# Two-layer attention tower with smoothed input, gated expert and int8 feed-forward

A Trainium2 kernel in raw Bass, and a series of changes to it. Each change is traced through the code, then its result is given.

Each of the 8 passes of a hardware loop takes one batch element through input smoothing, two attention layers and two feed-forward stages, with `sp` moving data, `pe` multiplying and transposing, `act` and `dve` emptying PSUM, and `pool` masking and helping with norms and rotary sums. Two PSUM slots are shared by most products: `USES` numbers every use, `take` lets `pe` fill use k once use k - 2 is done, `filled` and `consumed` count into `full` and `done`. Scores go through two further banks, `st`, and the value sums through `acc`. Order between engines comes only from semaphores: a `Signal` holds a semaphore and its increments per pass, and `need` waits for the pass number times that count plus n.

## The inputs

The reference program's inputs, by name, type and shape:

~~~text
x: float32 [8, 128, 750]
L0_tok_W: float32 [256, 128]
L0_tok_b: float32 [256]
L0_attn_Wqvk: float32 [256, 768]
L0_attn_Wo: float32 [256, 256]
L0_ffn_Wg: float32 [8, 256]
L0_ffn_ln_scale: float32 [8, 256]
L0_ffn_ln_bias: float32 [8, 256]
L0_ffn_W1: float32 [8, 256, 64]
L0_ffn_b1: float32 [8, 64]
L0_ffn_W2: float32 [8, 64, 256]
L0_ffn_b2: float32 [8, 256]
L1_attn_Wqkv: float32 [768, 256]
L1_attn_Wo: float32 [256, 256]
L1_ffn_rhs: float32 [256, 256]
~~~

## The kernel

This version passes the check below. Parts that the changes do not touch are left out, as marked.

~~~python
from contextlib import ExitStack
import numpy as np
import concourse.bass as bass
from concourse import mybir
F32 = mybir.dt.float32
BF16 = mybir.dt.bfloat16
ALU = mybir.AluOpType
ACT = mybir.ActivationFunctionType
AX = mybir.AxisListType
B, C_IN, T = 8, 128, 750
D, H, DH = 256, 16, 16
E, HID = 8, 64
TB = 125
NT = T // TB
HALF = T // 2
KC = D // 128
GH = 4
NG = H // GH
HPC = 128 // DH
ALPHA = 0.1
EPS = 1e-5
MAGIC = 1.5 * 2.0 ** 23
INT8_MAX = 127.0
NEG = -1e30
Q_PARTS = (0, 0, 1, 1, 0, 2)
K_PARTS = (0, 1, 0, 1, 2, 0)
NSTRIP = len(Q_PARTS)
KROWS = NSTRIP * DH
SROWS = KROWS + 3
MAX_UNITS = ([(0, 0, 4), (1, 0, 4)] + [(i, j, 2) for i in (2, 3) for j in (0, 2)]
             + [(i, j, 1) for i in (4, 5) for j in range(4)])
CHUNKS = [
# ... lines 33 to 39 left out
NCH = len(CHUNKS)
WIDTH = [sum(q1 - q0 for _, q0, q1, _ in ch) for ch in CHUNKS]
DIAGONAL = [0, None, (0, 375), 0, 0, 0]
NMASKED = sum(d is not None for d in DIAGONAL) * GH
CUT = 500
RING = 3
LEAD = 7
LAYERS = 2
NORMS = 5
# ... lines 49 to 67 left out
ORDER = attention_order()
def slot_uses():
    uses = [("tok", n) for n in range(3)]
    def turned(what):
        return [(what, c) for c in range(KC)]
# ... lines 73 to 93 left out
USES = {key: k for k, key in enumerate(slot_uses())}
PER_SLOT = ((len(USES) + 1) // 2, len(USES) // 2)
def tower(nc, x, W, b, Wqvk, Wo0, Wg, ln_scale, ln_bias, W1, b1, W2, b2, Wqkv, Wo1, rhs,
          ident, causal, cosines, sines, pick, out):
    ctx = ExitStack()
    with ctx:
        def sb(name, shape, dt=F32):
            return ctx.enter_context(nc.sbuf_tensor(name, shape, dt))
        def sem(name):
            return ctx.enter_context(nc.semaphore(name))
# ... lines 104 to 106 left out
        def early_weight(rows, *dims):
            n = int(np.prod(dims))
            v = probs_raw[0:rows, early[0]:early[0] + n]
            early[0] += n
            letters = "abcd"[:len(dims)]
            names = {c: d for c, d in zip(letters, dims)}
            return v.rearrange(f"p ({' '.join(letters)}) -> p {' '.join(letters)}", **names) if len(dims) > 1 else v
        pickf = early_weight(32, 4, 128)
        w_tok = early_weight(128, KC, 128)
# ... lines 116 to 184 left out
        mkt = sb("mkt", [32, NT, TB], BF16)
        am = sb("am", [TB, 3, NT])
        qb = sb("qb", [TB, NT, D], BF16)
        qbt = sb("qbt", [128, KC, T], BF16)
        slot = [ctx.enter_context(nc.psum_tensor(f"slot{i}", [128, 2, 512], F32)) for i in range(2)]
        st = [ctx.enter_context(nc.psum_tensor(f"st{i}", [128, 512], F32)) for i in range(2)]
        acc = ctx.enter_context(nc.psum_tensor("acc", [128, 2, 512], F32))
        slotb = [s[:].bitcast(BF16) for s in slot]
        stb = [s[:].bitcast(BF16) for s in st]
        class Signal:
            def __init__(self, name, per):
                self.sem, self.per, self.name = sem(name), per, name
        turn = {}
        def need(eng, signal, n):
            eng.wait_ge(signal.sem, turn[eng] * signal.per + n)
            if eng in stands_apart:
                stand_apart(eng)
        stands_apart = []
        def stand_apart(eng):
            eng.sem_inc(s_waited, 1)
        full = [Signal(f"slot{i}_full", PER_SLOT[i]) for i in range(2)]
        done = [Signal(f"slot{i}_done", PER_SLOT[i]) for i in range(2)]
        s_weights = sem("weights_loaded")
        s_setup = {n: sem(f"setup_{n}") for n in ("pool", "act", "dve", "pe", "b2", "side")}
# ... lines 209 to 223 left out
        s_ms = Signal("shift_parts", LAYERS * NG * 4)
        s_mrow = [Signal(f"shift_row{i}", LAYERS * (NG // 2) * 3 * 16) for i in range(2)]
        s_scores = Signal("scores_ready", LAYERS * NG * NCH * GH)
        s_exp = Signal("exp_done", LAYERS * NG * NCH * GH)
        s_masked = Signal("masked", LAYERS * NG * NMASKED)
        s_pv = Signal("values_summed", LAYERS * NG * NCH)
        s_osb = Signal("sums_copied", LAYERS * NG)
        s_rden = Signal("denominators", LAYERS * NG)
        s_qr = Signal("rotary_done", NT)
        s_gate = Signal("gate_steps", 5)
        s_mk = Signal("gate_masks", 2)
        s_amax = Signal("quant_scale", 3)
        s_quant = Signal("quant_steps", NT + 2)
        s_out = Signal("result_ready", 1)
        s_stored = Signal("stored", 16)
        def await_done(eng, *keys, free=None):
            at = {}
            for k in [USES[key] for key in keys] + ([] if free is None else [USES[free] - 2]):
                at[k % 2] = max(at.get(k % 2, 0), k // 2 + 1)
            for i, n in at.items():
                need(eng, done[i], n)
        def take(eng, key, *results):
            await_done(eng, *results, free=key)
            return slot[USES[key] % 2]
        def filled(ins, key):
            ins.then_inc(full[USES[key] % 2].sem, 1)
        def await_full(eng, key):
            k = USES[key]
            need(eng, full[k % 2], k // 2 + 1)
            return slot[k % 2]
        def consumed(ins, key):
            ins.then_inc(done[USES[key] % 2].sem, 1)
# ... lines 256 to 271 left out
        for c in range(KC):
            weights.append((w_1[:, c], W1.rearrange("e (c p) h -> c p e h", p=128)[c]))
        for c in range(4):
            weights.append((b_1[:, c:c + 1], b1.rearrange("(c e) h -> c (e h)", e=2)[c].rearrange("(p a) -> p a", a=1)))
        n_weights = 16 * len(weights)
        s_waited = sem("waited")
        block = ctx.enter_context(nc.Block())
        @block.sync
        def _(sp):
            for dst, src in weights:
                sp.dma_start(dst, src).then_inc(s_weights, 16)
            sp.wait_ge(s_setup["dve"], 11)
            sp.wait_ge(s_setup["pool"], 5)
            for p in range(3):
                sp.dma_start(b_2s[p * E:(p + 1) * E, :], b_2p[:, p, :]).then_inc(s_setup["b2"], 16)
            xv = x
            ov = out.rearrange("b (t p) d -> b p t d", p=TB)
            stands_apart.append(sp)
            with sp.Fori(0, B) as i:
                turn[sp] = i
                need(sp, s_ends, 0)
                need(sp, s_scan, 0)
                sp.dma_start(xin[:], xv[bass.ds(i, 1)].rearrange("a c t -> (a c) t")).then_inc(s_x.sem, 16)
                for layer in range(LAYERS):
                    for w in range(2):
                        dst = (qp, kp)[w]
                        if layer:
                            need(sp, s_pv, NG * NCH)
                        else:
                            need(sp, s_pv, 0)
                        need(sp, s_lowq, (layer * 2 + w + 1) * KC)
                        for strip, part in enumerate((Q_PARTS, K_PARTS)[w]):
                            for h in range(HPC):
                                sp.dma_start(
                                    dst[strip * DH:(strip + 1) * DH, h::HPC, :],
                                    parts[h * DH:(h + 1) * DH, w, part, :, :],
                                ).then_inc(s_packed.sem, 16)
                    for g in range(NG):
                        await_done(sp, ("att", layer, "shift", g))
                        for p in range(3):
                            n = GH * NT
                            sp.dma_start(
                                qp[KROWS + p:KROWS + p + 1, g * GH:(g + 1) * GH, :],
                                mt[p * n:(p + 1) * n, g % 2, :],
                            ).then_inc(s_mrow[g % 2].sem, 16)
                need(sp, s_out, 1)
                sp.dma_start(ov[bass.ds(i, 1)].rearrange("a p t d -> p (a t) d"), res[:]).then_inc(s_stored.sem, 16)
            sp.wait_ge(s_stored.sem, B * 16)
        @block.tensor
        def _(pe):
            mm = nc.tensor.matmul
            def setup():
                pe.wait_ge(s_weights, n_weights)
                pe.wait_ge(s_setup["pool"], 7)
                a = slot[0]
                for c in range(KC):
                    last = nc.tensor.transpose(a[:, 0, c * 128:(c + 1) * 128], w_tok[:, c, :], identf[:])
# ... lines 329 to 368 left out
                    last = mm(acc[0:TB, 1, c * 128:(c + 1) * 128], ones[:], r_diag[:, c, :], start=True, stop=True)
                last.then_inc(s_setup["pe"], 1)
                pe.wait_ge(s_setup["dve"], 12)
                pe.wait_ge(s_setup["act"], 8)
                pe.wait_ge(s_setup["b2"], 48)
            def turned(key, src, norm):
                for c in range(KC):
                    s = take(pe, (key, c))
                    for t in range(NT):
                        if c == 0:
                            need(pe, s_norm, norm * NT + t + 1)
                        last = nc.tensor.transpose(s[:, t // 3, t % 3 * TB:t % 3 * TB + TB],
                                                   src[:, t, c * 128:(c + 1) * 128], identf[0:TB, 0:TB])
                    filled(last, (key, c))
            def attention(layer):
                heads = layer * NG * NCH * GH
                sent = [0, 0]
                def max_unit(g, u):
                    i, h0, nh = MAX_UNITS[u]
                    key = ("att", layer, "max", g, u)
                    s = take(pe, key)
                    n = (i + 1) * TB
                    for j in range(nh):
                        h = g * GH + h0 + j
                        q = qp[0:KROWS, h, i * TB:(i + 1) * TB]
                        if nh == 4:
                            per = 4 if i == 0 else 2
                            pieces = [(j // per, j % per * n, 0, n)]
                        elif nh == 2:
                            pieces = [(j, 0, 0, n)]
# ... lines 399 to 401 left out
                        for bank, col, k0, k1 in pieces:
                            diag = k1 == n
                            last = mm(s[0:TB, bank, col:col + k1 - k0], q, kp[0:KROWS, h, k0:k1],
                                      start=True, stop=not diag, skip_group_check=True)
                            if diag:
                                at = col + n - TB - k0
# ... lines 408 to 410 left out
                def shift(g):
                    key = ("att", layer, "shift", g)
                    s = take(pe, key)
                    need(pe, s_ms, (layer * NG + g + 1) * 4)
                    n = 3 * GH * NT
                    filled(nc.tensor.transpose(slotb[USES[key] % 2][0:n, 0, 0:TB],
                                               ms[:, g % 2, :, :].rearrange("p a b -> p (a b)"),
                                               identb[0:TB, 0:TB]), key)
                def scores(g, c):
                    for j in range(GH):
                        n = heads + (g * NCH + c) * GH + j
                        h = g * GH + j
                        if n >= 2:
                            need(pe, s_exp, n - 1)
                        else:
                            need(pe, s_exp, 0)
                        for kb, q0, q1, col in CHUNKS[c]:
                            last = mm(st[n % 2][0:TB, col:col + q1 - q0], kp[:, h, kb * TB:(kb + 1) * TB],
                                      qp[:, h, q0:q1], start=True, stop=True, skip_group_check=True)
                        last.then_inc(s_scores.sem, 1)
                def values(g, c):
                    chunk = (layer * NG + g) * NCH + c
                    if DIAGONAL[c] is None:
                        need(pe, s_exp, (chunk + 1) * GH)
                    else:
                        before = sum(d is not None for d in DIAGONAL[:c + 1]) * GH
                        need(pe, s_masked, (layer * NG + g) * NMASKED + before)
                    if g == 0 and c == 0:
                        await_done(pe, ("v", layer, 0), ("v", layer, 1))
                    if c == 0:
                        need(pe, s_osb, layer * NG + g)
                    for kb, q0, q1, col in CHUNKS[c]:
                        for a, z in ((q0, min(q1, CUT)), (max(q0, CUT), q1)):
                            if a >= z:
                                continue
                            bank = a >= CUT
                            for j in range(GH):
                                ring = chunk % RING * GH + j
# ... lines 449 to 453 left out
                def turn_sums(g):
                    key = ("att", layer, "turn", g)
                    s = take(pe, key)
                    need(pe, s_osb, layer * NG + g + 1)
                    for t in range(NT):
                        last = nc.tensor.transpose(s[0:TB, t // 3, t % 3 * 128:t % 3 * 128 + 128],
                                                   os_[:, t * TB:(t + 1) * TB], identf[:])
                    filled(last, key)
                need(pe, s_packed, (layer + 1) * 2 * NSTRIP * HPC * 16)
                late = None
                for o in ORDER:
                    if o[0] == "max":
                        max_unit(o[1], o[2])
                    elif o[0] == "shift":
                        shift(o[1])
                    elif o[0] == "turn":
                        if o[1] == NG - 1:
                            values(*late)
                            late = None
                        turn_sums(o[1])
                    else:
                        g, c = o[1], o[2]
                        if c == 0:
                            need(pe, s_mrow[g % 2], (layer * (NG // 2) + g // 2 + 1) * 48)
                        scores(g, c)
                        if late is not None:
                            values(*late)
                        late = (g, c)
            def project(layer, w_o):
                for c in range(KC):
                    key = (("ao", layer), c)
                    s = take(pe, key, ("att", layer, "turn", NG - 1))
                    for t in range(NT):
                        last = nc.tensor.transpose(s[:, t // 3, t % 3 * TB:t % 3 * TB + TB],
                                                   xn[:, t, c * 128:(c + 1) * 128], identf[0:TB, 0:TB])
                    filled(last, key)
                by_blocks([("wo", layer, n) for n in range(2)], both(("ao", layer)), xt, lambda c: w_o[:, c, :], KC)
            def both(key):
                return [(key, c) for c in range(KC)]
            def by_blocks(keys, after, lhs, rhs_of, nk, more=None):
                for n, key in enumerate(keys):
                    s = take(pe, key, *after)
                    for j in range(3):
                        t = n * 3 + j
                        o = s[0:TB, j // 2, j % 2 * D:j % 2 * D + D]
                        for c in range(nk):
                            last = mm(o, lhs[:, c, t * TB:(t + 1) * TB], rhs_of(c), start=(c == 0),
                                      stop=(c == nk - 1 and more is None))
                        if more is not None:
                            last = mm(o, more[0][:, t, :], more[1], start=False, stop=True)
                    filled(last, key)
            def features_by(key, after, weight, extra=None):
                s = take(pe, key, *after)
                for half in range(2):
                    for c in range(KC):
                        last = mm(s[:, half, 0:HALF], weight(c), xt[:, c, half * HALF:(half + 1) * HALF],
                                  start=(c == 0), stop=(c == KC - 1 and extra is None))
                    if extra is not None:
                        last = mm(s[:, half, 0:HALF], extra,
                                  mkt[:, half * 3:half * 3 + 3, :].rearrange("p a b -> p (a b)"), start=False, stop=True)
                filled(last, key)
            setup()
            with pe.Fori(0, B) as i:
                turn[pe] = i
                need(pe, s_ewma, 1)
                for n in range(3):
                    s = take(pe, ("tok", n))
                    for j in range(2):
                        t = n * 2 + j
                        last = mm(s[0:TB, j, 0:D], fwd[:, t * TB:(t + 1) * TB], wt_tok[:], start=True, stop=True)
                    filled(last, ("tok", n))
                turned(("xt", 1), xn, 0)
                for w in range(2):
# ... lines 527 to 532 left out
                turned(("xt", 2), xn, 1)
                s = take(pe, ("logit",), *both(("xt", 2)))
                for t in range(NT):
                    for c in range(KC):
# ... lines 537 to 539 left out
                turned(("xt", 3), xh, 2)
                s = take(pe, ("mask",))
                need(pe, s_mk, 2)
                for t in range(NT):
# ... lines 544 to 546 left out
                for m in range(4):
                    features_by(("w1", m), [("mask",), *both(("xt", 3))], lambda k, m=m: w_1s[:, k, m * 128:(m + 1) * 128], pickb[:, m, :])
                by_blocks([("w2", n) for n in range(2)], [("w1", m) for m in range(4)], ghid, lambda c: w_2[:, c, :], 4, (mkt, b_2s[:]))
                turned(("xt", 4), xn, 3)
                for n in range(3):
                    s = take(pe, ("qktok", n), *both(("xt", 4)))
                    for j in range(2):
                        t = n * 2 + j
# ... lines 555 to 559 left out
                for w in range(2):
                    for c in range(KC):
                        s = take(pe, ("qk", 1, w, c))
                        for t in range(NT):
                            need(pe, s_qr, t + 1)
# ... lines 565 to 570 left out
                key = ("xt", 5, "q")
                s = take(pe, key)
                need(pe, s_quant, NT + 2)
                for c in range(KC):
# ... lines 575 to 580 left out
        def _(act):
            def copy(o, i):
                return nc.scalar.activation(o, i, ACT.Copy)
# ... lines 584 to 601 left out
            def copy_turned(key):
                for c in range(KC):
                    s = await_full(act, (key, c))
                    consumed(copy(xt[:, c, :].rearrange("p (a n) -> p a n", a=2), s[:, :, 0:HALF]), (key, c))
            def copy_v(layer):
                for n in range(2):
                    s = await_full(act, ("v", layer, n))
                    copy(va[:, n * 3:n * 3 + 2, :, 0:DH],
                         s[0:TB, 0, :].rearrange("p (t h d) -> p t h d", t=2, h=H))
                    consumed(copy(va[:, n * 3 + 2, :, 0:DH],
                                  s[0:TB, 1, 0:D].rearrange("p (h d) -> p h d", h=H)), ("v", layer, n))
            def high_parts(layer):
                for w in range(2):
                    for c in range(KC):
                        s = await_full(act, ("qk", layer, w, c))
                        need(act, s_packed, layer * 2 * NSTRIP * HPC * 16)
                        copy(parts[:, w, 0, c, :].rearrange("p (a n) -> p a n", a=2), s[:, :, 0:HALF])\
                            .then_inc(s_high.sem, 1)
            def attention(layer):
                scale = 1.0 / 16.0 if layer == 0 else 0.25
                for o in ORDER:
                    if o[0] == "shift":
                        key = ("att", layer) + o
                        g = o[1]
                        await_full(act, key)
                        need(act, s_mrow[g % 2], (layer * (NG // 2) + g // 2) * 48)
                        consumed(copy(mt[:, g % 2, :], slotb[USES[key] % 2][0:3 * GH * NT, 0, 0:TB]), key)
                    elif o[0] == "chunk":
                        g, c = o[1], o[2]
                        chunk = (layer * NG + g) * NCH + c
                        for j in range(GH):
                            n = chunk * GH + j
                            need(act, s_scores, n + 1)
                            need(act, s_pv, max(chunk - RING + 1, 0))
                            nc.scalar.activation(probs[:, chunk % RING * GH + j, 0:WIDTH[c]],
                                                 st[n % 2][0:TB, 0:WIDTH[c]], ACT.Exp, scale=scale)\
                                .then_inc(s_exp.sem, 1)
                        if c == 0 and g > 0:
                            copy_sums(layer, g - 1)
                copy_sums(layer, NG - 1)
            def copy_sums(layer, g):
                need(act, s_pv, (layer * NG + g + 1) * NCH)
                if g > 0:
                    await_full(act, ("att", layer, "turn", g - 1))
                copy(os_[:, 0:CUT], acc[:, 0, 0:CUT])
                copy(os_[:, CUT:T], acc[:, 1, 0:T - CUT]).then_inc(s_osb.sem, 1)
# ... lines 648 to 680 left out
        def _(pool):
            def setup():
                g = nc.gpsimd
                g.memset(decay[:], 1.0 - ALPHA).then_inc(s_setup["pool"], 1)
                g.memset(ones[:], 1.0).then_inc(s_setup["pool"], 1)
                g.memset(neghalf[:], -0.5).then_inc(s_setup["pool"], 1)
                g.memset(va[:], 0.0).then_inc(s_setup["pool"], 1)
                g.memset(b_2s[:], 0.0).then_inc(s_setup["pool"], 1)
                pool.wait_ge(s_setup["pool"], 5)
                g.memset(va[:, :, :, DH:DH + 1], 1.0).then_inc(s_setup["pool"], 1)
                for e in range(E):
                    last = g.memset(rank[:, e:e + 1], float(E - e))
                last.then_inc(s_setup["pool"], 1)
            def norm(n):
                need(pool, s_mv, n + 1)
                nc.gpsimd.tensor_scalar(veps[:], mv[:, :, 1], EPS, None, ALU.add).then_inc(s_veps.sem, 1)
                need(pool, s_veps, n + 1)
                nc.gpsimd.tensor_tensor(rstd[:], veps[:], neghalf[:], ALU.pow).then_inc(s_rstd.sem, 1)
            def low_parts(layer):
                for w in range(2):
                    for c in range(KC):
                        n = (layer * 2 + w) * KC + c
                        need(pool, s_mid, n + 1)
                        need(pool, s_packed, layer * 2 * NSTRIP * HPC * 16)
                        nc.gpsimd.tensor_tensor(parts[:, w, 2, c, :], rest[:, n % 2, :], parts[:, w, 1, c, :],
                                                ALU.subtract).then_inc(s_lowq.sem, 1)
            def attention(layer):
                for g in range(NG):
                    for c in range(NCH):
                        if DIAGONAL[c] is None:
                            continue
                        chunk = (layer * NG + g) * NCH + c
                        for j in range(GH):
                            need(pool, s_exp, chunk * GH + j + 1)
                            p = probs[:, chunk % RING * GH + j, :]
                            if c == 2:
                                v, pattern = p[:, 0:500].rearrange("p (a n) -> p a n", a=4)[:, 0::3, :], [[0, 2], [1, TB]]
                            else:
                                v, pattern = p[:, 0:TB], [[1, TB]]
                            nc.gpsimd.affine_select(out=v, in_=v, compare_op=ALU.is_ge, fill=0.0, base=0,
                                                    pattern=pattern, channel_multiplier=-1).then_inc(s_masked.sem, 1)
            setup()
            stands_apart.append(pool)
            with pool.Fori(0, B) as i:
                turn[pool] = i
                norm(0)
                low_parts(0)
                attention(0)
                norm(1)
                norm(2)
                norm(3)
                for t in range(NT):
                    if t % 2 == 0:
                        await_done(pool, ("qktok", t // 2))
                    nc.gpsimd.tensor_tensor(qr[:, t, :], qr[:, t, :], rot[:, t % 2, :], ALU.add).then_inc(s_qr.sem, 1)
                low_parts(1)
                attention(1)
                norm(4)
        @block.vector
        def _(dve):
            v = nc.vector
            def setup():
# ... lines 743 to 750 left out
                src = st[1][:].rearrange("p (c n) -> p c n", c=KC)
                v.tensor_reduce(r_abs[:, 0, :], src, AX.X, ALU.max, apply_absolute_value=True).then_inc(n, 1)
                dve.wait_ge(n, 4)
                v.tensor_scalar(r_abs[:, 1, :], r_abs[:, 0, :], 1e-12, 1.0 / INT8_MAX, ALU.max, ALU.mult).then_inc(n, 1)
                dve.wait_ge(n, 5)
                v.reciprocal(r_abs[:, 2, :], r_abs[:, 1, :]).then_inc(n, 1)
# ... lines 757 to 761 left out
                dve.wait_ge(n, 7)
                v.tensor_scalar(rhs_t[:], rhs_t[:], -INT8_MAX, MAGIC, ALU.max, ALU.add).then_inc(s_b2c, 1)
                dve.wait_ge(s_b2c, 1)
                v.tensor_scalar(rq_t[:], rhs_t[:], MAGIC, None, ALU.subtract).then_inc(n, 1)
                v.tensor_copy(b_2p[:, 0, :], b_2[:]).then_inc(s_b2c, 1)
                dve.wait_ge(s_b2c, 2)
# ... lines 768 to 773 left out
                for c in range(KC):
                    for e in range(E):
                        v.tensor_scalar(w_1s[:, c, e * HID:(e + 1) * HID], w_1[:, c, e, :],
                                        lnt[:, 0, c, e:e + 1], None, ALU.mult)
                v.tensor_tensor(b_1[:], b_1[:], b_1e[:], ALU.add).then_inc(n, 1)
                dve.wait_ge(s_setup["act"], 8)
                dve.wait_ge(s_setup["pool"], 7)
            def norm(n, src, dst, ready=None):
                for t in range(NT):
                    if ready is not None:
                        ready(t)
                    last = v.bn_stats(stats[:, t, :], src[:, t, :])
                last.then_inc(s_stats.sem, 1)
                need(dve, s_stats, n + 1)
                stand_apart(dve)
                for t in range(NT):
                    last = v.bn_aggr(mv[:, t, :], stats[:, t, :])
                last.then_inc(s_mv.sem, 1)
                need(dve, s_rstd, n + 1)
                for t in range(NT):
                    v.tensor_scalar(dst[:, t, :], src[:, t, :], mv[:, t, 0:1], rstd[:, t:t + 1],
                                    ALU.subtract, ALU.mult).then_inc(s_norm.sem, 1)
            def add_slots(keys, extra=None):
                for n, key in enumerate(keys):
                    s = await_full(dve, key)
                    a, z = res[:, n * 3:n * 3 + 2, :], res[:, n * 3 + 2, :]
                    v.tensor_tensor(a, s[0:TB, 0, :].rearrange("p (t d) -> p t d", t=2), a, ALU.add)
                    consumed(v.tensor_tensor(z, s[0:TB, 1, 0:D], z, ALU.add), key)
            def lower_parts(layer):
                for w in range(2):
                    for c in range(KC):
                        n = (layer * 2 + w) * KC + c
                        key = ("qk", layer, w, c)
                        s = await_full(dve, key)
                        need(dve, s_high, n + 1)
                        if n >= 2:
                            need(dve, s_lowq, n - 1)
                        else:
                            need(dve, s_lowq, 0)
                        two = "p (a n) -> p a n"
                        consumed(v.tensor_tensor(rest[:, n % 2, :].rearrange(two, a=2), s[:, :, 0:HALF],
                                                 parts[:, w, 0, c, :].rearrange(two, a=2), ALU.subtract), key)
                        await_done(dve, key)
                        v.tensor_copy(parts[:, w, 1, c, :], rest[:, n % 2, :]).then_inc(s_mid.sem, 1)
            def attention(layer):
                for o in ORDER:
                    key = ("att", layer) + o
                    if o[0] == "max":
                        g, u = o[1], o[2]
                        i, h0, nh = MAX_UNITS[u]
                        s = await_full(dve, key)
                        n = (i + 1) * TB
                        if i == 0:
                            src = s[0:TB, 0, 0:4 * n].rearrange("p (h t) -> p h t", h=4)
                        elif i == 1:
                            src = s[0:TB, :, 0:2 * n].rearrange("p b (h t) -> p b h t", h=2)
                        else:
                            src = s[0:TB, :, 0:(n if nh == 2 else -(-n // 2))]
                        consumed(v.tensor_reduce(mx[:, g % 2, h0:h0 + nh, i], src,
                                                 AX.XY if nh == 1 else AX.X, ALU.max), key)
                        if u == len(MAX_UNITS) - 1:
                            split_maxima(layer, g)
                    elif o[0] == "turn":
                        g = o[1]
                        n = layer * NG + g
                        s = await_full(dve, key)
                        if g > 0:
                            await_done(dve, ("att", layer, "turn", g - 1))
                        sv = s[0:TB, :, 0:384].rearrange("p b (t h f) -> p b t h f", t=3, h=GH)
                        for bk in range(2):
                            last = v.reciprocal(rden[:, 3 * bk:3 * bk + 3, :], sv[:, bk, :, :, DH])
                        last.then_inc(s_rden.sem, 1)
                        need(dve, s_rden, n + 1)
                        for bk in range(2):
                            last = v.tensor_tensor(
                                xn[:, 3 * bk:3 * bk + 3, g * 64:(g + 1) * 64].rearrange("p t (h d) -> p t h d", h=GH),
                                sv[:, bk, :, :, 0:DH],
                                rden[:, 3 * bk:3 * bk + 3, :].unsqueeze(3).broadcast_to([TB, 3, GH, DH]), ALU.mult)
                        consumed(last, key)
            def split_maxima(layer, g):
                base = (layer * NG + g) * 4
                await_done(dve, ("att", layer, "max", g, len(MAX_UNITS) - 1))
                m = mx[:, g % 2].rearrange("p h i -> p (h i)")
                v.tensor_scalar(ms[:, g % 2, 0, :], m, -1.0, None, ALU.mult).then_inc(s_ms.sem, 1)
                need(dve, s_ms, base + 1)
                v.scalar_tensor_tensor(out=mr[:], in0=m, scalar=-1.0, in1=ms[:, g % 2, 0, :],
                                       op0=ALU.mult, op1=ALU.subtract).then_inc(s_ms.sem, 1)
                need(dve, s_ms, base + 2)
                v.tensor_copy(ms[:, g % 2, 1, :], mr[:]).then_inc(s_ms.sem, 1)
                need(dve, s_ms, base + 3)
                v.tensor_tensor(ms[:, g % 2, 2, :], mr[:], ms[:, g % 2, 1, :], ALU.subtract).then_inc(s_ms.sem, 1)
            setup()
            with dve.Fori(0, B) as i:
                turn[dve] = i
                need(dve, s_x, 16)
                v.tensor_scalar(xs[:], xin[:], ALPHA, None, ALU.mult).then_inc(s_xs.sem, 1)
                need(dve, s_xs, 1)
                v.tensor_tensor_scan(fwd[:, 1:T], decay[:, 1:T], xs[:, 1:T], xin[:, 0:1],
                                     ALU.mult, ALU.add).then_inc(s_scan.sem, 1)
                v.tensor_tensor_scan(bwd[:, 0:T - 1][:, ::-1], decay[:, 1:T], xs[:, 0:T - 1][:, ::-1],
                                     xin[:, T - 1:T], ALU.mult, ALU.add).then_inc(s_scan.sem, 1)
                need(dve, s_scan, 2)
                need(dve, s_ends, 2)
                v.tensor_tensor(fwd[:], fwd[:], bwd[:], ALU.add).then_inc(s_ewma.sem, 1)
                need(dve, s_stored, 0)
                for n in range(3):
                    s = await_full(dve, ("tok", n))
                    consumed(v.tensor_tensor(res[:, 2 * n:2 * n + 2, :], s[0:TB, :, 0:D],
                                             b_tok[:].unsqueeze(1).broadcast_to([TB, 2, D]), ALU.add), ("tok", n))
                await_done(dve, ("tok", 2))
                norm(0, res, xn)
                lower_parts(0)
                attention(0)
                add_slots([("wo", 0, n) for n in range(2)])
                await_done(dve, ("wo", 0, 1))
                norm(1, res, xn)
                norm(2, xn, xh, lambda t: need(dve, s_norm, NT + t + 1))
                s = await_full(dve, ("logit",))
                consumed(v.tensor_copy(lg[:], s[0:TB, 0, 0:NT * E].rearrange("p (t e) -> p t e", t=NT)), ("logit",))
                await_done(dve, ("logit",))
                v.tensor_reduce(lgm[:, 0, :], lg[:], AX.X, ALU.max).then_inc(s_gate.sem, 1)
                need(dve, s_gate, 1)
                v.tensor_tensor(sel[:], lg[:], lgm[:, 0, :].unsqueeze(2).broadcast_to([TB, NT, E]), ALU.is_equal)\
                    .then_inc(s_gate.sem, 1)
                need(dve, s_gate, 2)
                v.tensor_tensor(sel[:], sel[:], rank[:].unsqueeze(1).broadcast_to([TB, NT, E]), ALU.mult).then_inc(s_gate.sem, 1)
                need(dve, s_gate, 3)
                v.tensor_reduce(lgm[:, 1, :], sel[:], AX.X, ALU.max).then_inc(s_gate.sem, 1)
                need(dve, s_gate, 4)
                v.tensor_tensor(sel[:], sel[:], lgm[:, 1, :].unsqueeze(2).broadcast_to([TB, NT, E]), ALU.is_equal)\
                    .then_inc(s_gate.sem, 1)
                need(dve, s_gate, 5)
                for r in range(3):
                    last = v.tensor_copy(mk[:, :, r * E:(r + 1) * E], sel[:])
                last.then_inc(s_mk.sem, 1)
                v.tensor_scalar(mk[:, :, 3 * E:4 * E], sel[:], -NEG, NEG, ALU.mult, ALU.add).then_inc(s_mk.sem, 1)
                add_slots([("w2", n) for n in range(2)])
                await_done(dve, ("w2", 1))
                norm(3, res, xn)
                for n in range(3):
                    key = ("qktok", n)
                    s = await_full(dve, key)
                    need(dve, s_qr, 2 * n)
                    for j in range(2):
                        t = 2 * n + j
                        v.tensor_tensor(qr[:, t, :].rearrange("p (h d) -> p h d", d=DH),
                                        s[0:TB, j, :].rearrange("p (h d) -> p h d", d=DH),
                                        cos_sb[:, t, :].unsqueeze(1).broadcast_to([TB, 2 * H, DH]), ALU.mult)
                        pairs = "p (h f two) -> p h f two"
                        last = v.tensor_tensor(
                            rot[:, j, :].rearrange(pairs, f=DH // 2, two=2),
                            s[0:TB, j, :].rearrange(pairs, f=DH // 2, two=2)[:, :, :, ::-1],
                            sin_sb[:, t, :].rearrange("p (f two) -> p f two", two=2).unsqueeze(1)
                            .broadcast_to([TB, 2 * H, DH // 2, 2]), ALU.mult)
                    consumed(last, key)
                lower_parts(1)
                attention(1)
                add_slots([("wo", 1, n) for n in range(2)])
                await_done(dve, ("wo", 1, 1))
                norm(4, res, xn)
                need(dve, s_norm, NORMS * NT)
                v.tensor_reduce(am[:, 0, :], xn[:], AX.X, ALU.max, apply_absolute_value=True).then_inc(s_amax.sem, 1)
                need(dve, s_amax, 1)
                v.tensor_scalar(am[:, 1, :], am[:, 0, :], 1e-12, 1.0 / INT8_MAX, ALU.max, ALU.mult).then_inc(s_amax.sem, 1)
                need(dve, s_amax, 2)
                v.reciprocal(am[:, 2, :], am[:, 1, :]).then_inc(s_amax.sem, 1)
                need(dve, s_amax, 3)
                for t in range(NT):
                    v.tensor_scalar(xh[:, t, :], xn[:, t, :], am[:, 2, t:t + 1], INT8_MAX, ALU.mult, ALU.min)\
                        .then_inc(s_quant.sem, 1)
                need(dve, s_quant, NT)
                v.tensor_scalar(xh[:], xh[:], -INT8_MAX, MAGIC, ALU.max, ALU.add).then_inc(s_quant.sem, 1)
                need(dve, s_quant, NT + 1)
                v.tensor_scalar(qb[:], xh[:], MAGIC, None, ALU.subtract).then_inc(s_quant.sem, 1)
                for n in range(2):
                    key = ("ffn", n)
                    s = await_full(dve, key)
                    for j in range(3):
                        t = n * 3 + j
                        last = v.scalar_tensor_tensor(out=xh[:, t, :], in0=s[0:TB, j // 2, j % 2 * D:j % 2 * D + D],
                                                      scalar=am[:, 1, t:t + 1], in1=r_scale[:],
                                                      op0=ALU.mult, op1=ALU.mult)
                    consumed(last, key)
                await_done(dve, ("ffn", 1))
                v.tensor_tensor(res[:], res[:], xh[:], ALU.add).then_inc(s_out.sem, 1)
_IN = ['x', 'L0_tok_W', 'L0_tok_b', 'L0_attn_Wqvk', 'L0_attn_Wo', 'L0_ffn_Wg', 'L0_ffn_ln_scale', 'L0_ffn_ln_bias',
       'L0_ffn_W1', 'L0_ffn_b1', 'L0_ffn_W2', 'L0_ffn_b2', 'L1_attn_Wqkv', 'L1_attn_Wo', 'L1_ffn_rhs']
def _tables():
    pos = np.arange(T, dtype=np.float32)
    freqs = np.exp(np.float32(-np.log(10000.0)) * np.arange(0, DH, 2, dtype=np.float32) / np.float32(DH))
    angles = np.repeat(pos[:, None] * freqs.astype(np.float32)[None, :], 2, axis=-1)
    sign = np.tile(np.array([-1.0, 1.0], np.float32), DH // 2)
    causal = np.where(np.arange(TB)[None, :] > np.arange(TB)[:, None], np.float32(NEG), np.float32(0.0))
    pick = np.zeros((32, 4, 128), np.float32)
    for e in range(E):
# ... lines 969 to 974 left out
def kernel(**inputs):
    import concourse.bacc as _bacc
    from concourse.bass_utils import run_bass_kernel_spmd as _run
    nc = _bacc.Bacc("TRN2", target_bir_lowering=False, num_devices=1)
    arrays = {f"in_{n}": np.ascontiguousarray(inputs[n]) for n in _IN}
    arrays |= {f"table_{n}": a for n, a in _tables().items()}
    args = [nc.dram_tensor(n, a.shape, mybir.dt.from_np(a.dtype), kind="ExternalInput").ap() for n, a in arrays.items()]
    out = nc.dram_tensor("out", (B, T, D), F32, kind="ExternalOutput").ap()
    tower(nc, *args, out)
    r = _run(nc, [arrays], core_ids=[0])
    return r.results[0]["out"]
~~~

## The check

Each version is built for the chip and then run in the instruction-level simulator with its race detector on. The run must end, and the outputs must be finite and agree with the reference within bounds. A version can fail by a data race (a PSUM bank conflict among them), a semaphore race, a deadlock, NaN or inf, wrong values, a read of memory that it has not written, or a refusal by the build. The simulator fills memory that was never written with NaN and refuses most reads of bytes that still belong to an earlier tile.

## Change 1, to the kernel above

~~~diff
--- before.py
+++ after.py
@@ -191,12 +191,14 @@
         acc = ctx.enter_context(nc.psum_tensor("acc", [128, 2, 512], F32))
         slotb = [s[:].bitcast(BF16) for s in slot]
         stb = [s[:].bitcast(BF16) for s in st]
+        signals = []
         class Signal:
             def __init__(self, name, per):
-                self.sem, self.per, self.name = sem(name), per, name
+                self.sem, self.per = sem(name), per
+                signals.append(self)
         turn = {}
         def need(eng, signal, n):
-            eng.wait_ge(signal.sem, turn[eng] * signal.per + n)
+            eng.wait_ge(signal.sem, turn[eng] * signal.per + (n + 1))
             if eng in stands_apart:
                 stand_apart(eng)
         stands_apart = []
@@ -280,6 +282,8 @@
         def _(sp):
             for dst, src in weights:
                 sp.dma_start(dst, src).then_inc(s_weights, 16)
+            for signal in signals:
+                sp.sem_inc(signal.sem, 1)
             sp.wait_ge(s_setup["dve"], 11)
             sp.wait_ge(s_setup["pool"], 5)
             for p in range(3):
@@ -316,7 +320,7 @@
                             ).then_inc(s_mrow[g % 2].sem, 16)
                 need(sp, s_out, 1)
                 sp.dma_start(ov[bass.ds(i, 1)].rearrange("a p t d -> p (a t) d"), res[:]).then_inc(s_stored.sem, 16)
-            sp.wait_ge(s_stored.sem, B * 16)
+            sp.wait_ge(s_stored.sem, B * 16 + 1)
         @block.tensor
         def _(pe):
             mm = nc.tensor.matmul
~~~

The change has `sp` raise the semaphore of every `Signal` by one at start, makes `need` and the last wait on `s_stored` ask for one more, and drops the `name` field. Two things are to be checked: whether every wait on a `Signal` semaphore allows for the extra one, and whether `sp`'s increments can share semaphores with other engines and DMAs without a race.

The printed waits on a `Signal` go through `need`, directly or by `await_done` and `await_full`, and it now asks for `turn[eng] * signal.per + (n + 1)`. One goes past it: `sp.wait_ge(s_stored.sem, B * 16 + 1)`, where 8 stores of 16 and the extra one make 129. `s_weights` and the `s_setup` entries are plain semaphores, and their waits keep their counts. Every constructor call ends in `signals.append(self)`, ahead of `block`, so each shifted wait has a shifted semaphore.

`sp` runs the increments with no wait in front of them and before its `Fori`. Its DMAs on `s_x`, `s_packed`, `s_mrow` and `s_stored` are issued later, so these semaphores rest at 1 + 16m, and the waits ask for just such values, whole DMAs. The vector engine enters its loop through `need(dve, s_x, 16)`, a wait for 17 that the load behind the increments meets. A semaphore is a sum: a missing extra one could lengthen a wait but never let it through early; whether the sharing races rests on order, and here `sp`'s increments stand ahead of the load for which the vector engine's loop waits.

Verdict: it passes the check.

Result: the version passed the check.

## Change 2, to the kernel above

~~~diff
--- before.py
+++ after.py
@@ -230,10 +230,11 @@
         s_osb = Signal("sums_copied", LAYERS * NG)
         s_rden = Signal("denominators", LAYERS * NG)
         s_qr = Signal("rotary_done", NT)
-        s_gate = Signal("gate_steps", 5)
+        s_gate = Signal("gate_steps", 6)
         s_mk = Signal("gate_masks", 2)
         s_amax = Signal("quant_scale", 3)
         s_quant = Signal("quant_steps", NT + 2)
+        s_y = Signal("ffn_product", 3)
         s_out = Signal("result_ready", 1)
         s_stored = Signal("stored", 16)
         def await_done(eng, *keys, free=None):
~~~

The change raises the per-pass count of `s_gate` from 5 to 6 and declares a new `Signal`, `s_y`, with a per-pass count of 3. Two things are to be checked: whether `s_gate` is incremented in each pass of the loop as often as its declared count says, and whether the semaphore that `s_y` allocates can be had and left without increments or waits.

Five vector instructions per pass carry `.then_inc(s_gate.sem, 1)`: the reduce into `lgm[:, 0, :]`, the first `ALU.is_equal`, the product with `rank`, the reduce into `lgm[:, 1, :]` and the second `ALU.is_equal`. After each stands `need(dve, s_gate, n)` with n from 1 to 5. In pass 0 the base is 0, the five waits are met one by one, and the semaphore ends at 5.

In pass 1 the base is `turn[eng] * signal.per`, now 6. The reduce into `lgm[:, 0, :]` brings the semaphore from 5 to 6, and `need(dve, s_gate, 1)` asks for 7. The increment that would make it 7 sits on the `ALU.is_equal` behind this very wait, in the same queue. The vector engine waits for its own later instruction, and `pe`, waiting for `s_mk`, stops behind it.

`s_y` takes one of the 256 semaphores on the core, of which some are reserved. No printed line uses its name, and the diff adds neither an increment nor a `need` for it, so its count of 3 holds nobody. The gate steps alone stop the kernel.

Verdict: it deadlocks.

Result: the version deadlocked.

~~~text
DeadlockException: Deadlock detected!
simulate(): machine quiescent with 19 timeline(s) still parked — deadlock:
  Core 0: DVE waits for an instruction of its own.
  The program has branches, so an instruction said to be still to come may never run.
  Core 0: DVE is stuck at I-6089 (TensorTensor, kernel.py:897): gate_steps (Sem136) is 6 and must be >= 7. DVE I-6083 (TensorReduce, kernel.py:895) adds 1 on each pass of its loop, and DVE is stuck in that loop at I-6089; 4 more instructions would add to it
~~~

## Change 3, to the kernel above

This one passes the check and is taken as given; a later change starts from it.

~~~diff
--- before.py
+++ after.py
@@ -853,6 +853,7 @@
             def split_maxima(layer, g):
                 base = (layer * NG + g) * 4
                 await_done(dve, ("att", layer, "max", g, len(MAX_UNITS) - 1))
+                await_done(dve, ("att", layer, "max", g, len(MAX_UNITS) - 2))
                 m = mx[:, g % 2].rearrange("p h i -> p (h i)")
                 v.tensor_scalar(ms[:, g % 2, 0, :], m, -1.0, None, ALU.mult).then_inc(s_ms.sem, 1)
                 need(dve, s_ms, base + 1)
@@ -880,12 +881,14 @@
                     s = await_full(dve, ("tok", n))
                     consumed(v.tensor_tensor(res[:, 2 * n:2 * n + 2, :], s[0:TB, :, 0:D],
                                              b_tok[:].unsqueeze(1).broadcast_to([TB, 2, D]), ALU.add), ("tok", n))
-                await_done(dve, ("tok", 2))
+                for n in range(3):
+                    await_done(dve, ("tok", n))
                 norm(0, res, xn)
                 lower_parts(0)
                 attention(0)
                 add_slots([("wo", 0, n) for n in range(2)])
-                await_done(dve, ("wo", 0, 1))
+                for n in range(2):
+                    await_done(dve, ("wo", 0, n))
                 norm(1, res, xn)
                 norm(2, xn, xh, lambda t: need(dve, s_norm, NT + t + 1))
                 s = await_full(dve, ("logit",))
@@ -908,7 +911,8 @@
                 last.then_inc(s_mk.sem, 1)
                 v.tensor_scalar(mk[:, :, 3 * E:4 * E], sel[:], -NEG, NEG, ALU.mult, ALU.add).then_inc(s_mk.sem, 1)
                 add_slots([("w2", n) for n in range(2)])
-                await_done(dve, ("w2", 1))
+                for n in range(2):
+                    await_done(dve, ("w2", n))
                 norm(3, res, xn)
                 for n in range(3):
                     key = ("qktok", n)
@@ -929,7 +933,8 @@
                 lower_parts(1)
                 attention(1)
                 add_slots([("wo", 1, n) for n in range(2)])
-                await_done(dve, ("wo", 1, 1))
+                for n in range(2):
+                    await_done(dve, ("wo", 1, n))
                 norm(4, res, xn)
                 need(dve, s_norm, NORMS * NT)
                 v.tensor_reduce(am[:, 0, :], xn[:], AX.X, ALU.max, apply_absolute_value=True).then_inc(s_amax.sem, 1)
@@ -954,7 +959,8 @@
                                                       scalar=am[:, 1, t:t + 1], in1=r_scale[:],
                                                       op0=ALU.mult, op1=ALU.mult)
                     consumed(last, key)
-                await_done(dve, ("ffn", 1))
+                for n in range(2):
+                    await_done(dve, ("ffn", n))
                 v.tensor_tensor(res[:], res[:], xh[:], ALU.add).then_inc(s_out.sem, 1)
 _IN = ['x', 'L0_tok_W', 'L0_tok_b', 'L0_attn_Wqvk', 'L0_attn_Wo', 'L0_ffn_Wg', 'L0_ffn_ln_scale', 'L0_ffn_ln_bias',
        'L0_ffn_W1', 'L0_ffn_b1', 'L0_ffn_W2', 'L0_ffn_b2', 'L1_attn_Wqkv', 'L1_attn_Wo', 'L1_ffn_rhs']
~~~

## Change 4, on top of change 3

~~~diff
--- before.py
+++ after.py
@@ -853,7 +853,6 @@
             def split_maxima(layer, g):
                 base = (layer * NG + g) * 4
                 await_done(dve, ("att", layer, "max", g, len(MAX_UNITS) - 1))
-                await_done(dve, ("att", layer, "max", g, len(MAX_UNITS) - 2))
                 m = mx[:, g % 2].rearrange("p h i -> p (h i)")
                 v.tensor_scalar(ms[:, g % 2, 0, :], m, -1.0, None, ALU.mult).then_inc(s_ms.sem, 1)
                 need(dve, s_ms, base + 1)
@@ -881,8 +880,7 @@
                     s = await_full(dve, ("tok", n))
                     consumed(v.tensor_tensor(res[:, 2 * n:2 * n + 2, :], s[0:TB, :, 0:D],
                                              b_tok[:].unsqueeze(1).broadcast_to([TB, 2, D]), ALU.add), ("tok", n))
-                for n in range(3):
-                    await_done(dve, ("tok", n))
+                await_done(dve, ("tok", 2))
                 norm(0, res, xn)
                 lower_parts(0)
                 attention(0)
~~~

The change removes the wait for the last-but-one max unit from `split_maxima` and replaces the loop of waits over the three `tok` uses with one wait for `("tok", 2)`. Two things are to be checked: whether all writes of `mx` have landed before `split_maxima` reads it, and whether all rows of `res` have landed before `norm(0, res, xn)` reads them.

The reduces write `mx[:, g % 2, h0:h0 + nh, i]` on the vector engine, and `split_maxima`, called on unit 13, reads that half of `mx` on the same engine. The wait left there asks `done` for the use of unit 13, and that count comes from `consumed` on its reduce. Vector instructions run in strict FIFO. The Trainium skill, "VectorE: DVE Perf Modes", finds a read stale directly behind its writer; a semaphore or one intervening vector instruction removes that. Unit 13 has the semaphore, and the reduces of the units ahead of it stand before its reduce in that FIFO, so the wait for its count covers them too and `mx` is whole.

The three adds write `res[:, 2 * n:2 * n + 2, :]`, rows 0-1, 2-3 and 4-5. `("tok", 2)` is use 2, so the remaining wait asks `done[0]` for 2: the increments of uses 0 and 2. Use 1 counts in `done[1]`, which is not asked, but its add precedes that of use 2 in the queue, and the wait is met only when use 2 completes. `v.bn_stats` in `norm(0, res, xn)` reads six finished rows.

Verdict: it passes the check.

Result: the version passed the check.

## Change 5, on top of change 1

~~~diff
--- before.py
+++ after.py
@@ -379,7 +379,7 @@
                 for c in range(KC):
                     s = take(pe, (key, c))
                     for t in range(NT):
-                        if c == 0:
+                        if norm is not None and c == 0:
                             need(pe, s_norm, norm * NT + t + 1)
                         last = nc.tensor.transpose(s[:, t // 3, t % 3 * TB:t % 3 * TB + TB],
                                                    src[:, t, c * 128:(c + 1) * 128], identf[0:TB, 0:TB])
@@ -439,8 +439,6 @@
                     else:
                         before = sum(d is not None for d in DIAGONAL[:c + 1]) * GH
                         need(pe, s_masked, (layer * NG + g) * NMASKED + before)
-                    if g == 0 and c == 0:
-                        await_done(pe, ("v", layer, 0), ("v", layer, 1))
                     if c == 0:
                         need(pe, s_osb, layer * NG + g)
                     for kb, q0, q1, col in CHUNKS[c]:
@@ -486,7 +484,9 @@
             def project(layer, w_o):
                 for c in range(KC):
                     key = (("ao", layer), c)
-                    s = take(pe, key, ("att", layer, "turn", NG - 1))
+                    s = take(pe, key)
+                    for g in range(NG):
+                        await_done(pe, ("att", layer, "turn", g))
                     for t in range(NT):
                         last = nc.tensor.transpose(s[:, t // 3, t % 3 * TB:t % 3 * TB + TB],
                                                    xn[:, t, c * 128:(c + 1) * 128], identf[0:TB, 0:TB])
~~~

The change lets `turned` skip its `s_norm` wait when `norm` is `None`, drops the wait for the `v` slots from `values`, and makes `project` wait for every `turn` slot. Two things are to be checked: whether `copy_v`'s writes of `va` are ordered before the matmuls in `values`, and whether all of `xn` is written before `project` transposes it.

`copy_v` writes `va` on the scalar engine, and the second copy for each n, behind the first in a strict FIFO, carries `consumed` for `("v", layer, n)`. `pe` fills those uses before `attention(layer)`, or the dropped wait would have held it for good; the loop itself fills only max, shift and turn uses. The first `values` comes after the scores of chunk 0, which need `s_mrow[0]` and so the shift of group 0 and its 14 max units. These are uses on both slots, and `take` for use k waits for `k // 2` counts, every earlier use of that slot. `pe` has thereby waited for both `v` counts. The printed `turned` calls pass 0 to 3, so their `s_norm` waits remain.

Turn g writes `xn` columns `g * 64:(g + 1) * 64` in two multiplies for blocks 0-2 and 3-5, the second carrying `consumed(last, key)`; the first is ahead of it in the vector FIFO. `project` now waits for `done` of turns 0 to 3: 4 * 64 = 256 columns, all of `D`. `turn_sums` filled for those four uses earlier on `pe`, and the vector engine's counts need nothing from `project`. Each transpose reads finished data.

Verdict: it passes the check.

Result: the version passed the check.

## Change 6, on top of change 4

~~~diff
--- before.py
+++ after.py
@@ -191,12 +191,14 @@
         acc = ctx.enter_context(nc.psum_tensor("acc", [128, 2, 512], F32))
         slotb = [s[:].bitcast(BF16) for s in slot]
         stb = [s[:].bitcast(BF16) for s in st]
+        signals = []
         class Signal:
             def __init__(self, name, per):
-                self.sem, self.per, self.name = sem(name), per, name
+                self.sem, self.per = sem(name), per
+                signals.append(self)
         turn = {}
         def need(eng, signal, n):
-            eng.wait_ge(signal.sem, turn[eng] * signal.per + n)
+            eng.wait_ge(signal.sem, turn[eng] * signal.per + (n + 1))
             if eng in stands_apart:
                 stand_apart(eng)
         stands_apart = []
@@ -280,6 +282,8 @@
         def _(sp):
             for dst, src in weights:
                 sp.dma_start(dst, src).then_inc(s_weights, 16)
+            for signal in signals:
+                sp.sem_inc(signal.sem, 1)
             sp.wait_ge(s_setup["dve"], 11)
             sp.wait_ge(s_setup["pool"], 5)
             for p in range(3):
@@ -316,7 +320,7 @@
                             ).then_inc(s_mrow[g % 2].sem, 16)
                 need(sp, s_out, 1)
                 sp.dma_start(ov[bass.ds(i, 1)].rearrange("a p t d -> p (a t) d"), res[:]).then_inc(s_stored.sem, 16)
-            sp.wait_ge(s_stored.sem, B * 16)
+            sp.wait_ge(s_stored.sem, B * 16 + 1)
         @block.tensor
         def _(pe):
             mm = nc.tensor.matmul
~~~

The change collects every `Signal` in `signals`, has `sp` add one to each semaphore at start, and adds one to the counts in `need` and in the last wait on `s_stored`. Two things are to be checked: whether `sp`'s increments are safe on semaphores that other engines and DMAs also increment, and whether every wait on a `Signal` semaphore includes the added one.

`sp` issues its increments behind the weight DMAs and ahead of its `Fori`, where its loads and stores on `Signal` semaphores begin. `s_x`, `s_packed`, `s_mrow` and `s_stored` then grow by 16 per DMA from 1. For layer 0 `pe`'s wait on `s_packed` asks in pass 0 for 2 * 6 * 8 * 16 + 1 = 1537, the extra one and 96 whole DMAs. `done` is raised by `consumed` on the scalar and vector engines: for use k the wait asks for `k // 2 + 1` and one more, which `sp`'s one and `k // 2` uses do not reach. No wait passes early, and no increment of `sp` waits for anything.

`await_done`, `await_full` and the direct calls all end in `need`, so they ask for `(n + 1)`; this includes the loops over the `wo`, `w2` and `ffn` slots in the version it starts from. The wait outside `need` reads `sp.wait_ge(s_stored.sem, B * 16 + 1)`, 129, against 1 + 8 * 16. Waits on plain semaphores such as `s_setup` keep their counts, matching semaphores that get no extra one.

Verdict: it passes the check.

Result: the version passed the check.

## Change 7, on top of change 1

~~~diff
--- before.py
+++ after.py
@@ -320,7 +320,7 @@
                             ).then_inc(s_mrow[g % 2].sem, 16)
                 need(sp, s_out, 1)
                 sp.dma_start(ov[bass.ds(i, 1)].rearrange("a p t d -> p (a t) d"), res[:]).then_inc(s_stored.sem, 16)
-            sp.wait_ge(s_stored.sem, B * 16 + 1)
+            sp.wait_ge(s_stored.sem, B * 16)
         @block.tensor
         def _(pe):
             mm = nc.tensor.matmul
~~~

The change lowers `sp`'s last wait on `s_stored` from `B * 16 + 1` to `B * 16`, while the start-up increment of every `Signal` stays. Two things are to be checked: whether `s_stored` at `B * 16` means that every store into `out` has landed, and whether the vector engine's wait on `s_stored` still keeps `res` from being overwritten before its store has read it.

`s_stored` starts at 1 through `sp.sem_inc(signal.sem, 1)`, and each of the 8 stores of `res` adds 16, so the values between stores are 1, 17, 33 and on to 113 and 129. The last wait asks for `B * 16`, 128, which lies inside the eighth store. Its sixteen counts are not one event: by the Trainium skill, "DMA: Bandwidth & Descriptors", each engine taking part posts its own +1 behind its own data, and only the full sixteen means that all of it has landed. At 128 one of the eighth store's counts is still out, and with it one engine's share of `out`.

The vector engine's `need(dve, s_stored, 0)` asks for 16 * i + 1 in pass i: 1 in pass 0, 113 in pass 7. These are values between stores, so `res` is rewritten only after the previous store's full count, and this place holds.

The wait that ends `sp`'s program can therefore pass part-way through the eighth store, on the chip too, with rows of the last batch element not yet in `out`.

Verdict: it fails with a semaphore race.

Result: the version failed with a semaphore race.

~~~text
SemaphoreRace: SP (I-6654) waits for semaphore $141 stored >= 128, which can be met part-way through SP (I-425) (incremented it to 129): on hardware the wait may pass before all of it has landed.
~~~
